# A change to a kernel

A Trainium2 kernel in Tile for eight cores. Each change is traced through the code before it is run; then its result is given, and at the end why.

## The inputs

From the reference program:

~~~python
kernel_name = 'mk_xattn_ffn_d1_seqx_r4_842b16'
~~~

The reference program's inputs, by name, type and shape, before any split over the cores:

~~~text
x: bfloat16 [8, 512, 256]
ctx_1024: bfloat16 [8, 512, 256]
L0_xattn_wq: bfloat16 [256, 256]
L0_xattn_bq: bfloat16 [256]
L0_xattn_wk: bfloat16 [256, 256]
L0_xattn_bk: bfloat16 [256]
L0_xattn_wv: bfloat16 [256, 256]
L0_xattn_bv: bfloat16 [256]
L0_xattn_wo: bfloat16 [256, 256]
L0_xattn_bo: bfloat16 [256]
L0_ffn_Wg: bfloat16 [256, 8]
L0_ffn_bg: bfloat16 [8]
L0_ffn_W1: bfloat16 [8, 256, 512]
L0_ffn_b1: bfloat16 [8, 512]
L0_ffn_W2: bfloat16 [8, 512, 256]
L0_ffn_b2: bfloat16 [8, 256]
~~~

## The kernel

This version passes the check below.

~~~python
import ml_dtypes
import numpy as np
import concourse.bass as bass
import concourse.tile as tile
from concourse import mybir
BF = mybir.dt.bfloat16
F32 = mybir.dt.float32
ACT = mybir.ActivationFunctionType
ALU = mybir.AluOpType
AX = mybir.AxisListType
ET = mybir.EngineType
NH, DH, D, T, E, HID = 16, 16, 256, 512, 8, 512
NC = 4
SAFE = 64.0
def input_shard_spec():
    ax = ("core_a", "core_b", "hbm")
    return {"x": (ax, None, None), "ctx_1024": (ax, None, None)}
def _consts():
    c = np.zeros((128, 128 + 128 + 128), np.float32)
    c[:, :128] = np.eye(128)
    for j in range(4):
        c[32 * j + 16, 128 + 32 * j : 128 + 32 * j + 32] = 1.0
        for g in range(4):
            c[32 * j : 32 * j + 16, 256 + 32 * g + j] = 1.0
    return c.astype(ml_dtypes.bfloat16)
def kernel(tc: tile.TileContext, ins: dict, outs: list) -> None:
    nc = tc.nc
    out = outs[0]
    consts_d = nc.inline_tensor(_consts(), name="kconsts")
    nc.scalar.preload_act_table_set("natural_log_exp_and_others")
    gd = [nc.dram_tensor(f"gdram{c}", [E, 128], BF) for c in range(NC)]
    with (
        tc.sbuf_pool(name="res", bufs=1) as res,
        tc.sbuf_pool(name="pt", bufs=6) as ptp,
        tc.sbuf_pool(name="wk", bufs=2) as wk,
        tc.psum_pool(name="ps", bufs=2) as ps,
        tc.manual_schedule(engines={ET.PE, ET.Activation}),
    ):
        def psS(dt=F32, shape=(128, 2, 512)):
            return ps.tile(list(shape), dt, tag="s", name="s", bufs=3)
        def psM(shape, dt=F32):
            return ps.tile(list(shape), dt, tag="m", name="m", bufs=2)
        x_sb = res.tile([128, 4, D], BF, name="x_sb")
        ctx_sb = res.tile([128, 4, D], BF, name="ctx_sb")
        w_sb = {k: res.tile([128, 2, D], BF, name="w_" + k) for k in "qkvo"}
        cst = res.tile([128, 384], BF, name="cst")
        b1r = res.tile([32, 128], BF, name="b1r")
        bqr = res.tile([4, 128], BF, name="bqr")
        bkr = res.tile([4, 128], BF, name="bkr")
        bv_bc = res.tile([128, D], BF, name="bv_bc")
        bg_bc = res.tile([128, E], BF, name="bg_bc")
        wg_sb = res.tile([128, 2, E], BF, name="wg_sb")
        b2_sb = res.tile([128, D], BF, name="b2_sb")
        w1_sb = res.tile([128, 2 * E, HID], BF, name="w1_sb")
        w2_sb = res.tile([128, 4 * E, D], BF, name="w2_sb")
        wqT = res.tile([128, 2, NH, 32], BF, name="wqT")
        wkT = res.tile([128, 2, NH, 32], BF, name="wkT")
        wvT = res.tile([128, 2, D], BF, name="wvT")
        wop = res.tile([128, 2, NH, 32], BF, name="wop")
        woT = res.tile([128, 4, D], BF, name="woT")
        vaug = res.tile([128, 4, NH, 32], BF, name="vaug")
        qT = res.tile([128, 4, T], BF, name="qT")
        kT = res.tile([128, 4, T], BF, name="kT")
        ident, sel, blk = cst[:, 0:128], cst[:, 128:256], cst[:, 256:384]
        xv = ins["x"][0].rearrange("(t p) d -> p t d", p=128)
        def wload(eng, k):
            eng.dma_start(out=w_sb[k][:], in_=ins["L0_xattn_w" + k].rearrange("(o p) i -> p o i", p=128))
        nc.gpsimd.memset(bqr[:], 0.0)
        nc.gpsimd.memset(bkr[:], 0.0)
        nc.gpsimd.memset(bkr[:].rearrange("g (j d) -> g j d", d=32)[:, :, 16:17], 1.0)
        nc.scalar.dma_start(out=x_sb[:, 0:1, :], in_=xv[:, 0:1, :])
        nc.sync.dma_start(out=cst[:], in_=consts_d[:, :])
        nc.sync.dma_start(out=ctx_sb[:], in_=ins["ctx_1024"][0].rearrange("(t p) d -> p t d", p=128))
        wload(nc.scalar, "k")
        wload(nc.sync, "q")
        nc.gpsimd.dma_start(out=bqr[:].rearrange("g (j d) -> g j d", d=32)[:, :, 0:16], in_=ins["L0_xattn_bq"].rearrange("(g j d) -> g j d", g=4, j=4))
        nc.gpsimd.dma_start(out=bkr[:].rearrange("g (j d) -> g j d", d=32)[:, :, 0:16], in_=ins["L0_xattn_bk"].rearrange("(g j d) -> g j d", g=4, j=4))
        wload(nc.scalar, "v")
        nc.sync.dma_start(out=x_sb[:, 1:4, :], in_=xv[:, 1:4, :])
        nc.gpsimd.dma_start(out=bv_bc[:], in_=ins["L0_xattn_bv"][:].partition_broadcast(128))
        nc.sync.dma_start(out=b1r[:], in_=ins["L0_ffn_b1"].rearrange("e (h p) -> (e h) p", p=128))
        wload(nc.sync, "o")
        nc.gpsimd.dma_start(out=bg_bc[:], in_=ins["L0_ffn_bg"][:].partition_broadcast(128))
        nc.sync.dma_start(out=wg_sb[:], in_=ins["L0_ffn_Wg"].rearrange("(k p) e -> p k e", p=128))
        w1v = ins["L0_ffn_W1"].rearrange("e (k p) h -> p (e k) h", p=128)
        w2v = ins["L0_ffn_W2"].rearrange("e (h p) d -> p (e h) d", p=128)
        for i in range(2):
            nc.sync.dma_start(out=w1_sb[:, 8 * i : 8 * i + 8, :], in_=w1v[:, 8 * i : 8 * i + 8, :])
        for i in range(2):
            nc.sync.dma_start(out=w2_sb[:, 16 * i : 16 * i + 16, :], in_=w2v[:, 16 * i : 16 * i + 16, :])
        cpw = res.tile([128, 8], F32, name="cpw")
        cex = res.tile([128, 8], F32, name="cex")
        iot = res.tile([128, E], F32, name="iot")
        onec = res.tile([128, 1], BF, name="onec")
        gTs = res.tile([128, NC, 128], BF, name="gTs")
        gpad = res.tile([128, NC, 128], BF, name="gpad")
        nc.vector.memset(wkT[:], 0.0)
        nc.vector.memset(cpw[:], -0.5)
        nc.gpsimd.memset(wqT[:], 0.0)
        nc.gpsimd.memset(vaug[:, :, :, 16:32], 1.0)
        nc.gpsimd.memset(wop[:], 0.0)
        nc.gpsimd.memset(cex[:], float(np.e))
        nc.gpsimd.memset(b2_sb[:], 0.0)
        nc.gpsimd.memset(gpad[:], 0.0)
        nc.gpsimd.memset(onec[:], 1.0)
        for e in range(E):
            nc.gpsimd.memset(iot[:, e : e + 1], float(e))
        nc.sync.dma_start(out=b2_sb[0:E, :], in_=ins["L0_ffn_b2"][:, :])
        def ln_rows(src, dst, tg):
            st = wk.tile([128, 6], F32, name="st" + tg)
            mv = wk.tile([128, 2], F32, name="mv" + tg)
            ve = wk.tile([128, 1], F32, name="ve" + tg)
            rs = wk.tile([128, 1], F32, name="rs" + tg)
            nc.vector.bn_stats(out=st[:], in_=src)
            nc.vector.bn_aggr(out=mv[:], in_=st[:])
            nc.vector.tensor_scalar(out=ve[:], in0=mv[:, 1:2], scalar1=1e-5, scalar2=None, op0=ALU.add)
            nc.gpsimd.tensor_tensor(out=rs[:], in0=ve[:], in1=cpw[:, 0:1], op=ALU.pow)
            nc.vector.tensor_scalar(out=dst, in0=src, scalar1=mv[:, 0:1], scalar2=rs[:, 0:1], op0=ALU.subtract, op1=ALU.mult)
        def wtrans(k, dst, eng):
            pt = psM((128, 2, D), BF)
            for kb in range(2):
                for o in range(2):
                    nc.tensor.transpose(pt[:, kb, o * 128 : (o + 1) * 128], w_sb[k][:, o, kb * 128 : (kb + 1) * 128], ident)
            if k in "qk":
                o_ap, i_ap = dst[:, :, :, 0:16], pt[:].rearrange("p k (h d) -> p k h d", d=16)
            else:
                o_ap, i_ap = dst[:], pt[:]
            if eng is nc.scalar:
                nc.scalar.copy(out=o_ap, in_=i_ap)
            else:
                nc.vector.tensor_copy(out=o_ap, in_=i_ap)
        xn = res.tile([128, 4, D], BF, name="xn")
        xnT = res.tile([128, 2, T], BF, name="xnT")
        ctxT = res.tile([128, 2, T], BF, name="ctxT")
        bT = res.tile([128, 40], F32, name="bT")
        wqv = wqT[:].rearrange("p k h d -> p k (h d)")
        wkv = wkT[:].rearrange("p k h d -> p k (h d)")
        def q_trans(c):
            pt = psM((128, 2, 128), BF)
            for k in range(2):
                nc.tensor.transpose(pt[:, k, :], xn[:, c, k * 128 : (k + 1) * 128], ident)
            nc.vector.tensor_copy(out=xnT[:, :, c * 128 : (c + 1) * 128], in_=pt[:])
        def q_proj(c):
            p_ = psM((128, 4, 128))
            for g in range(4):
                for kb in range(2):
                    nc.tensor.matmul(p_[:, g, :], lhsT=wqv[:, kb, g * 128 : (g + 1) * 128], rhs=xnT[:, kb, c * 128 : (c + 1) * 128], start=kb == 0, stop=kb == 1)
            nc.vector.tensor_tensor(
                out=qT[:, :, c * 128 : (c + 1) * 128], in0=p_[:],
                in1=bT[:, 32:36].rearrange("p (g o) -> p g o", o=1).to_broadcast([128, 4, 128]), op=ALU.add,
            )
        def k_proj(g, eng):
            p_ = psM((128, T))
            for kb in range(2):
                nc.tensor.matmul(p_[:], lhsT=wkv[:, kb, g * 128 : (g + 1) * 128], rhs=ctxT[:, kb, :], start=kb == 0, stop=kb == 1)
            if eng is nc.vector:
                nc.vector.tensor_scalar(out=kT[:, g, :], in0=p_[:], scalar1=bT[:, 36 + g : 37 + g], scalar2=None, op0=ALU.add)
            else:
                nc.scalar.activation(out=kT[:, g, :], in_=p_[:], func=ACT.Identity, bias=bT[:, 36 + g : 37 + g])
        def v_proj(t2):
            p_ = psM((128, 2, D))
            for ti in range(2):
                t = 2 * t2 + ti
                for kb in range(2):
                    nc.tensor.matmul(p_[:, ti, :], lhsT=ctxT[:, kb, t * 128 : (t + 1) * 128], rhs=wvT[:, kb, :], start=kb == 0, stop=kb == 1)
            nc.vector.tensor_tensor(
                out=vaug[:, 2 * t2 : 2 * t2 + 2, :, 0:16],
                in0=p_[:].rearrange("p t (h d) -> p t h d", d=16),
                in1=bv_bc[:].rearrange("p (o h d) -> p o h d", o=1, d=16).to_broadcast([128, 2, NH, DH]),
                op=ALU.add,
            )
        def bias_trans():
            bpt = psM((128, 40), BF)
            nc.tensor.transpose(bpt[:, 32:36], bqr[:], ident[0:4, 0:4])
            nc.tensor.transpose(bpt[:, 36:40], bkr[:], ident[0:4, 0:4])
            nc.tensor.transpose(bpt[:, 0:32], b1r[:], ident[0:32, 0:32])
            nc.vector.tensor_copy(out=bT[:], in_=bpt[:])
        def wo_prep():
            for o in range(2):
                pt = psM((128, 4, 128), BF)
                for g in range(4):
                    nc.tensor.transpose(pt[:, g, :], wop[:, o, 4 * g : 4 * g + 4, :].rearrange("p h d -> p (h d)"), ident)
                nc.vector.tensor_copy(out=woT[:, :, o * 128 : (o + 1) * 128], in_=pt[:])
            nc.sync.dma_start(out=woT[16:17, 0, :], in_=ins["L0_xattn_bo"].rearrange("(o d) -> o d", o=1))
        def S(i):
            c, g = divmod(i, 4)
            ss = [psS(), psS()]
            for kb in range(4):
                for j in range(4):
                    nc.tensor.matmul(
                        ss[j // 2][:, j % 2, kb * 128 : (kb + 1) * 128],
                        lhsT=kT[32 * j : 32 * j + 32, g, kb * 128 : (kb + 1) * 128],
                        rhs=qT[32 * j : 32 * j + 32, g, c * 128 : (c + 1) * 128],
                        start=True, stop=True,
                    )
            return ss
        def EXP(s_):
            pt = ptp.tile([128, 2, 4, 128], BF, name="pt")
            nc.scalar.activation(out=pt[:].rearrange("p a b q -> p a (b q)"), in_=s_[:], func=ACT.Exp, scale=0.25)
            return pt
        U = [res.tile([128, 4, 128], BF, name=f"U{c}") for c in range(NC)]
        def PV(i, pts):
            c, g = divmod(i, 4)
            pv = psM((128, 128))
            for kb in range(4):
                for j in range(4):
                    nc.tensor.matmul(
                        pv[32 * j : 32 * j + 32, :], lhsT=vaug[:, kb, 4 * g + j, :], rhs=pts[j // 2][:, j % 2, kb, :],
                        start=kb == 0, stop=kb == 3,
                    )
            nc.vector.tensor_copy(out=U[c][:, g, :], in_=pv[:])
        x1 = [res.tile([128, D], F32, name=f"x1_{c}") for c in range(NC)]
        xn2T = [res.tile([128, 2, 128], BF, name=f"xn2T{c}") for c in range(NC)]
        ha = [res.tile([128, E, 4, 128], BF, name=f"ha{c}") for c in range(NC)]
        G = [res.tile([128, E, 128], BF, name=f"G{c}") for c in range(NC)]
        attnT = [res.tile([128, 4, 128], BF, name=f"attnT{c}") for c in range(NC)]
        xn2 = [res.tile([128, D], BF, name=f"xn2_{c}") for c in range(NC)]
        def ch_sel(c):
            z = psM((128, 512))
            nc.tensor.matmul(z[:], lhsT=sel, rhs=U[c][:].rearrange("p g q -> p (g q)"), start=True, stop=True)
            rz = wk.tile([128, 512], BF, name="rz")
            with nc.allow_low_precision("softmax scale"):
                nc.vector.reciprocal(out=rz[:], in_=z[:])
            nc.vector.tensor_tensor(out=attnT[c][:].rearrange("p g q -> p (g q)"), in0=U[c][:].rearrange("p g q -> p (g q)"), in1=rz[:], op=ALU.mult)
        def ch_out(c):
            p_ = psM((128, D))
            for g in range(4):
                nc.tensor.matmul(p_[:], lhsT=attnT[c][:, g, :], rhs=woT[:, g, :], start=g == 0, stop=g == 3)
            nc.vector.tensor_tensor(out=x1[c][:], in0=p_[:], in1=x_sb[:, c, :], op=ALU.add)
            ln_rows(x1[c][:], xn2[c][:], "2")
        def ch_tr(c):
            pt = psM((128, 2, 128), BF)
            for k in range(2):
                nc.tensor.transpose(pt[:, k, :], xn2[c][:, k * 128 : (k + 1) * 128], ident)
            nc.vector.tensor_copy(out=xn2T[c][:], in_=pt[:])
        def ch_lg(c):
            lg = psM((128, E))
            for kb in range(2):
                nc.tensor.matmul(lg[:], lhsT=xn2T[c][:, kb, :], rhs=wg_sb[:, kb, :], start=kb == 0, stop=kb == 1)
            z = wk.tile([128, E], F32, name="z")
            nc.vector.tensor_tensor(out=z[:], in0=lg[:], in1=bg_bc[:], op=ALU.add)
            m8 = wk.tile([128, 8], F32, name="m8")
            ix = wk.tile([128, 8], mybir.dt.uint32, name="ix")
            nc.vector.max(out=m8[:], in_=z[:])
            nc.vector.max_index(out=ix[:], in_max=m8[:], in_values=z[:])
            P = nc.gpsimd
            zs = wk.tile([128, E], F32, name="zs")
            P.tensor_scalar(out=zs[:], in0=z[:], scalar1=m8[:, 0:1], scalar2=0.2, op0=ALU.subtract, op1=ALU.mult)
            pr = wk.tile([128, E], F32, name="pr")
            P.tensor_tensor(out=pr[:], in0=cex[:], in1=zs[:], op=ALU.pow)
            ixf = wk.tile([128, 2], F32, name="ixf")
            P.tensor_copy(out=ixf[:], in_=ix[:, 0:2])
            mk = wk.tile([128, E], F32, name="mk")
            mk2 = wk.tile([128, E], F32, name="mk2")
            P.tensor_scalar(out=mk[:], in0=iot[:], scalar1=ixf[:, 0:1], scalar2=None, op0=ALU.is_equal)
            P.tensor_scalar(out=mk2[:], in0=iot[:], scalar1=ixf[:, 1:2], scalar2=None, op0=ALU.is_equal)
            P.tensor_tensor(out=mk[:], in0=mk[:], in1=mk2[:], op=ALU.add)
            ssum = wk.tile([128, 1], F32, name="ssum")
            nc.vector.tensor_reduce(out=ssum[:], in_=pr[:], axis=AX.X, op=ALU.add)
            pm = wk.tile([128, E], F32, name="pm")
            P.tensor_tensor(out=pm[:], in0=pr[:], in1=mk[:], op=ALU.mult)
            den = wk.tile([128, 1], F32, name="den")
            nc.vector.tensor_reduce(out=den[:], in_=pm[:], axis=AX.X, op=ALU.add)
            nc.vector.scalar_tensor_tensor(out=den[:], in0=ssum[:], scalar=1e-9, in1=den[:], op0=ALU.mult, op1=ALU.add)
            nc.vector.reciprocal(out=den[:], in_=den[:])
            nc.vector.tensor_scalar(out=gpad[:, c, 0:E], in0=pm[:], scalar1=den[:, 0:1], scalar2=None, op0=ALU.mult)
        def ch_gt(c):
            gp = psM((128, 128), BF)
            nc.tensor.transpose(gp[:], gpad[:, c, :], ident)
            nc.vector.tensor_copy(out=gTs[:, c, :], in_=gp[:])
            nc.sync.dma_start(out=gd[c][:, :], in_=gTs[0:E, c, :])
            nc.sync.dma_start(out=G[c][:], in_=gd[c][:, :].partition_broadcast(128))
        def w1_unit(c, e, pool):
            hp = pool((128, 4, 128)) if pool is psM else psS()[:, 0, :].rearrange("p (h q) -> p h q", h=4)
            for hb in range(4):
                for kb in range(2):
                    nc.tensor.matmul(hp[:, hb, :], lhsT=w1_sb[:, 2 * e + kb, hb * 128 : (hb + 1) * 128], rhs=xn2T[c][:, kb, :], start=kb == 0, stop=kb == 1)
            nc.vector.tensor_tensor(
                out=ha[c][:, e], in0=hp[:] if pool is psM else hp,
                in1=bT[:, 4 * e : 4 * e + 4].rearrange("p (h o) -> p h o", o=1).to_broadcast([128, 4, 128]), op=ALU.add,
            )
        sq = res.tile([128, 2, 4, T], BF, name="sq")
        def guard_sq():
            nc.gpsimd.tensor_tensor(out=sq[:, 1], in0=kT[:], in1=kT[:], op=ALU.mult)
            nc.gpsimd.tensor_tensor(out=sq[:, 0], in0=qT[:], in1=qT[:], op=ALU.mult)
        mxt = res.tile([128, 2], F32, name="mxt")
        def guard_n2(i):
            n2 = psM((128, T))
            for g in range(4):
                nc.tensor.matmul(n2[32 * g : 32 * g + 32, :], lhsT=blk[:, 32 * g : 32 * g + 32], rhs=sq[:, i, g, :], start=True, stop=True)
            nc.vector.tensor_reduce(out=mxt[:, i : i + 1], in_=n2[:], axis=AX.X, op=ALU.max)
        fi = res.tile([1, 1], mybir.dt.int32, name="fi")
        def guard_flag():
            fl = res.tile([128, 1], BF, name="fl")
            nc.vector.tensor_scalar(out=fl[:], in0=mxt[:, 0:1], scalar1=mxt[:, 1:2], scalar2=float((4 * SAFE) ** 2), op0=ALU.mult, op1=ALU.is_gt)
            fp = psM((1, 1))
            nc.tensor.matmul(fp[:], lhsT=fl[:], rhs=onec[:], start=True, stop=True)
            nc.vector.tensor_copy(out=fi[:], in_=fp[:])
        wtrans("k", wkT, nc.scalar)
        for t2 in range(2):
            pt = psS(BF, (128, 2, 256))
            for k in range(2):
                for b in range(2):
                    nc.tensor.transpose(pt[:, k, b * 128 : (b + 1) * 128], ctx_sb[:, 2 * t2 + b, k * 128 : (k + 1) * 128], ident)
            if t2 == 0:
                nc.scalar.copy(out=ctxT[:, :, 0:256], in_=pt[:])
            else:
                nc.vector.tensor_copy(out=ctxT[:, :, 256:512], in_=pt[:])
        ln_rows(x_sb[:, 0, :], xn[:, 0, :], "1")
        wtrans("q", wqT, nc.scalar)
        bias_trans()
        q_trans(0)
        k_proj(0, nc.scalar)
        q_proj(0)
        nxt = S(0)
        wtrans("v", wvT, nc.vector)
        k_proj(1, nc.vector)
        for c in range(1, 4):
            ln_rows(x_sb[:, c, :], xn[:, c, :], "1")
        nc.gpsimd.tensor_copy(out=wop[:, :, :, 0:16], in_=w_sb["o"][:].rearrange("p o (h d) -> p o h d", d=16))
        body = {}
        def at(i, *fs):
            body.setdefault(i, []).extend(fs)
        at(0, lambda: v_proj(0), lambda: v_proj(1), lambda: k_proj(2, nc.vector))
        at(1, lambda: k_proj(3, nc.vector), lambda: q_trans(1))
        at(2, lambda: q_proj(1), lambda: q_trans(2))
        at(3, lambda: q_proj(2), lambda: q_trans(3), lambda: q_proj(3))
        at(4, lambda: wo_prep())
        at(6, lambda: guard_n2(1))
        at(9, lambda: guard_n2(0))
        at(10, lambda: guard_flag())
        spec = []
        def att(i, *fs):
            spec.append((i, fs))
        for c in range(3):
            b = 4 * c + 4
            att(b, lambda c=c: ch_sel(c))
            att(b + 1, lambda c=c: ch_out(c))
            att(b + 3, lambda c=c: ch_tr(c), lambda c=c: ch_lg(c))
            att(b + 5, lambda c=c: ch_gt(c))
        w1s = {}
        order = [(c, e) for c in range(4) for e in range(8)]
        n_in = 0
        for b in range(7, 16):
            w1s[b] = order[n_in : n_in + 2]
            n_in += 2
        def attention(nxt, fillers):
            prev = None
            for i in range(16):
                p0 = EXP(nxt[0])
                n2 = S(i + 1) if i < 15 else None
                p1 = EXP(nxt[1])
                w = list(w1s.get(i, []))
                if prev is not None:
                    PV(i - 1, prev)
                if fillers:
                    for f in body.get(i, []):
                        f()
                if w and i % 4 == 0:
                    w1_unit(*w.pop(0), psM)
                for b, fs in spec:
                    if b == i:
                        for f in fs:
                            f()
                for ce in w:
                    w1_unit(*ce, psM)
                if i == 4 and fillers:
                    guard_sq()
                prev, nxt = (p0, p1), n2
            PV(15, prev)
        attention(nxt, True)
        flag = nc.values_load(fi[0:1, 0:1], min_val=0, max_val=128)
        with tc.If(flag > 0):
            mneg = res.tile([128, 4, 4, 4], F32, name="mneg")
            mnb = res.tile([128, 4, 4, 4], BF, name="mnb")
            for qb in range(4):
                for g in range(4):
                    for j in range(4):
                        p_ = psM((128, T))
                        nc.tensor.matmul(
                            p_[:], lhsT=qT[32 * j : 32 * j + 32, g, qb * 128 : (qb + 1) * 128],
                            rhs=kT[32 * j : 32 * j + 32, g, :], start=True, stop=True,
                        )
                        nc.vector.tensor_reduce(out=mneg[:, qb, j, g : g + 1], in_=p_[:], axis=AX.X, op=ALU.max)
            nc.vector.tensor_scalar(out=mnb[:], in0=mneg[:], scalar1=-1.0, scalar2=None, op0=ALU.mult)
            for j in range(4):
                p_ = psM((4, T), BF)
                for qb in range(4):
                    nc.tensor.transpose(p_[:, qb * 128 : (qb + 1) * 128], mnb[:, qb, j, :], ident)
                mT = wk.tile([4, T], BF, name="mT")
                nc.vector.tensor_copy(out=mT[:], in_=p_[:])
                for g in range(4):
                    nc.sync.dma_start(out=qT[32 * j + 16 : 32 * j + 17, g, :], in_=mT[g : g + 1, :])
            attention(S(0), False)
        rest = order[n_in:]
        done = 0
        rg = [list(range(8))]
        every = [res.tile([128, 8, D], BF, name=f"every{c}") for c in range(NC)]
        mine = [res.tile([128, D], BF, name=f"mine{c}") for c in range(NC)]
        def gelu(c, e2):
            hT = ptp.tile([128, 2, 4, 128], BF, name="hT")
            nc.scalar.activation(out=hT[:].rearrange("p a b q -> p (a b q)"), in_=ha[c][:, 2 * e2 : 2 * e2 + 2].rearrange("p a b q -> p (a b q)"), func=ACT.Gelu)
            hg = ptp.tile([128, 2, 4, 128], BF, name="hg")
            for a in range(2):
                eng = nc.gpsimd if (a == 1 and e2 % 4 != 3) else nc.vector
                eng.tensor_tensor(
                    out=hg[:, a], in0=hT[:, a],
                    in1=G[c][:, 2 * e2 + a, :].rearrange("p (o q) -> p o q", o=1).to_broadcast([128, 4, 128]), op=ALU.mult,
                )
            return hg
        ys = {}
        def w2(c, e2, hg):
            if e2 == 0:
                ys[c] = psS()[:, 0, 0:D]
                nc.tensor.matmul(ys[c], lhsT=gTs[:, c, :], rhs=b2_sb[:], start=True, stop=False)
            for a in range(2):
                for hb in range(4):
                    nc.tensor.matmul(ys[c], lhsT=hg[:, a, hb, :], rhs=w2_sb[:, 4 * (2 * e2 + a) + hb, :], start=False, stop=(e2 == 3 and a == 1 and hb == 3))
        def fin(c):
            nc.vector.tensor_tensor(out=mine[c][:], in0=ys[c], in1=x1[c][:], op=ALU.add)
            with tc.collective(replica_groups=rg, shared_outs=[every[c][:]], sems=1) as cc:
                (recv,) = cc.sems
                inc = cc.remote_dma_broadcast_einops(every[c][:], mine[c][:], remote_sem=recv, repeat="R p f -> S p R f")
                cc.wait_inc(recv, inc, acquire=[every[c][:]])
            nc.sync.dma_start(out=out[:, c * 128 : (c + 1) * 128, :].rearrange("r p d -> p r d"), in_=every[c][:])
        hgs = {(c, e2): gelu(c, e2) for c in range(2) for e2 in range(0)}
        rest2 = [x for x in rest if x[0] == 2]
        rest3 = [x for x in rest if x[0] == 3]
        w1_unit(*rest2[0], psM)
        ch_sel(3)
        for ce in rest2[1:2]:
            w1_unit(*ce, psM)
        ch_out(3)
        for ce in rest2[2:6]:
            w1_unit(*ce, psM)
        ch_tr(3)
        ch_lg(3)
        seq = [(c, e2) for c in range(NC) for e2 in range(4)]
        r3 = list(rest3)
        for n, (c, e2) in enumerate(seq):
            hg = gelu(c, e2)
            w2(c, e2, hg)
            if n == 2:
                ch_gt(2)
            if n >= 1 and r3:
                w1_unit(*r3.pop(0), psM)
            if n == 4:
                ch_gt(3)
            if e2 == 3:
                fin(c)
~~~

## The check

Each version is built for the chip and then run in the instruction-level simulator with its race detector on. The run must end, and the outputs must be finite and agree with the reference within bounds. A version can fail by a data race, a semaphore race, a deadlock, NaN or inf, wrong values, a read of memory that it has not written, or a refusal by the build. The simulator fills memory that was never written with NaN and refuses most reads of bytes that still belong to an earlier tile. Tile gives a tile its slot at its first write; tiles of one tag take their slots in the order in which the code first writes them, while other ready work may be reordered; a deadlock over slots is found when the kernel is built.

## Change 1, to the kernel above

~~~diff
--- before.py
+++ after.py
@@ -16,12 +16,11 @@
     ax = ("core_a", "core_b", "hbm")
     return {"x": (ax, None, None), "ctx_1024": (ax, None, None)}
 def _consts():
-    c = np.zeros((128, 128 + 128 + 128), np.float32)
+    c = np.zeros((128, 128 + 128), np.float32)
     c[:, :128] = np.eye(128)
     for j in range(4):
-        c[32 * j + 16, 128 + 32 * j : 128 + 32 * j + 32] = 1.0
         for g in range(4):
-            c[32 * j : 32 * j + 16, 256 + 32 * g + j] = 1.0
+            c[32 * j : 32 * j + 16, 128 + 32 * g + j] = 1.0
     return c.astype(ml_dtypes.bfloat16)
 def kernel(tc: tile.TileContext, ins: dict, outs: list) -> None:
     nc = tc.nc
@@ -34,7 +33,7 @@
         tc.sbuf_pool(name="pt", bufs=6) as ptp,
         tc.sbuf_pool(name="wk", bufs=2) as wk,
         tc.psum_pool(name="ps", bufs=2) as ps,
-        tc.manual_schedule(engines={ET.PE, ET.Activation}),
+        tc.manual_schedule(engines={ET.PE, ET.Activation, ET.DVE, ET.Pool}),
     ):
         def psS(dt=F32, shape=(128, 2, 512)):
             return ps.tile(list(shape), dt, tag="s", name="s", bufs=3)
@@ -43,7 +42,7 @@
         x_sb = res.tile([128, 4, D], BF, name="x_sb")
         ctx_sb = res.tile([128, 4, D], BF, name="ctx_sb")
         w_sb = {k: res.tile([128, 2, D], BF, name="w_" + k) for k in "qkvo"}
-        cst = res.tile([128, 384], BF, name="cst")
+        cst = res.tile([128, 256], BF, name="cst")
         b1r = res.tile([32, 128], BF, name="b1r")
         bqr = res.tile([4, 128], BF, name="bqr")
         bkr = res.tile([4, 128], BF, name="bkr")
@@ -56,12 +55,12 @@
         wqT = res.tile([128, 2, NH, 32], BF, name="wqT")
         wkT = res.tile([128, 2, NH, 32], BF, name="wkT")
         wvT = res.tile([128, 2, D], BF, name="wvT")
-        wop = res.tile([128, 2, NH, 32], BF, name="wop")
-        woT = res.tile([128, 4, D], BF, name="woT")
+        woT = res.tile([128, 2, D], BF, name="woT")
+        bo_bc = res.tile([128, D], BF, name="bo_bc")
         vaug = res.tile([128, 4, NH, 32], BF, name="vaug")
         qT = res.tile([128, 4, T], BF, name="qT")
         kT = res.tile([128, 4, T], BF, name="kT")
-        ident, sel, blk = cst[:, 0:128], cst[:, 128:256], cst[:, 256:384]
+        ident, blk = cst[:, 0:128], cst[:, 128:256]
         xv = ins["x"][0].rearrange("(t p) d -> p t d", p=128)
         def wload(eng, k):
             eng.dma_start(out=w_sb[k][:], in_=ins["L0_xattn_w" + k].rearrange("(o p) i -> p o i", p=128))
@@ -80,6 +79,7 @@
         nc.gpsimd.dma_start(out=bv_bc[:], in_=ins["L0_xattn_bv"][:].partition_broadcast(128))
         nc.sync.dma_start(out=b1r[:], in_=ins["L0_ffn_b1"].rearrange("e (h p) -> (e h) p", p=128))
         wload(nc.sync, "o")
+        nc.gpsimd.dma_start(out=bo_bc[:], in_=ins["L0_xattn_bo"][:].partition_broadcast(128))
         nc.gpsimd.dma_start(out=bg_bc[:], in_=ins["L0_ffn_bg"][:].partition_broadcast(128))
         nc.sync.dma_start(out=wg_sb[:], in_=ins["L0_ffn_Wg"].rearrange("(k p) e -> p k e", p=128))
         w1v = ins["L0_ffn_W1"].rearrange("e (k p) h -> p (e k) h", p=128)
@@ -95,59 +95,68 @@
         gTs = res.tile([128, NC, 128], BF, name="gTs")
         gpad = res.tile([128, NC, 128], BF, name="gpad")
         nc.vector.memset(wkT[:], 0.0)
-        nc.vector.memset(cpw[:], -0.5)
-        nc.gpsimd.memset(wqT[:], 0.0)
+        nc.vector.memset(wqT[:], 0.0)
+        nc.vector.memset(b2_sb[:], 0.0)
         nc.gpsimd.memset(vaug[:, :, :, 16:32], 1.0)
-        nc.gpsimd.memset(wop[:], 0.0)
+        nc.gpsimd.memset(cpw[:], -0.5)
         nc.gpsimd.memset(cex[:], float(np.e))
-        nc.gpsimd.memset(b2_sb[:], 0.0)
         nc.gpsimd.memset(gpad[:], 0.0)
         nc.gpsimd.memset(onec[:], 1.0)
         for e in range(E):
             nc.gpsimd.memset(iot[:, e : e + 1], float(e))
         nc.sync.dma_start(out=b2_sb[0:E, :], in_=ins["L0_ffn_b2"][:, :])
-        def ln_rows(src, dst, tg):
-            st = wk.tile([128, 6], F32, name="st" + tg)
-            mv = wk.tile([128, 2], F32, name="mv" + tg)
-            ve = wk.tile([128, 1], F32, name="ve" + tg)
-            rs = wk.tile([128, 1], F32, name="rs" + tg)
-            nc.vector.bn_stats(out=st[:], in_=src)
-            nc.vector.bn_aggr(out=mv[:], in_=st[:])
-            nc.vector.tensor_scalar(out=ve[:], in0=mv[:, 1:2], scalar1=1e-5, scalar2=None, op0=ALU.add)
-            nc.gpsimd.tensor_tensor(out=rs[:], in0=ve[:], in1=cpw[:, 0:1], op=ALU.pow)
-            nc.vector.tensor_scalar(out=dst, in0=src, scalar1=mv[:, 0:1], scalar2=rs[:, 0:1], op0=ALU.subtract, op1=ALU.mult)
+        xn = res.tile([128, 4, D], BF, name="xn")
+        xnT = res.tile([128, 2, T], BF, name="xnT")
+        ctxT = res.tile([128, 2, T], BF, name="ctxT")
+        bT = res.tile([128, 40], F32, name="bT")
+        xb = res.tile([128, 4, D], F32, name="xb")
+        wqv = wqT[:].rearrange("p k h d -> p k (h d)")
+        wkv = wkT[:].rearrange("p k h d -> p k (h d)")
+        def evac(eng, o, i):
+            if eng is nc.scalar:
+                nc.scalar.copy(out=o, in_=i)
+            else:
+                nc.vector.tensor_copy(out=o, in_=i)
+        def ln1(lo, hi):
+            n = hi - lo
+            st = wk.tile([128, n, 6], F32, name=f"st1_{lo}")
+            mv = wk.tile([128, n, 2], F32, name=f"mv1_{lo}")
+            ve = wk.tile([128, n], F32, name=f"ve1_{lo}")
+            rs = wk.tile([128, n], F32, name=f"rs1_{lo}")
+            for b in range(n):
+                nc.vector.bn_stats(out=st[:, b, :], in_=x_sb[:, lo + b, :])
+            for b in range(n):
+                nc.vector.bn_aggr(out=mv[:, b, :], in_=st[:, b, :])
+            nc.vector.tensor_scalar(out=ve[:], in0=mv[:, :, 1], scalar1=1e-5, scalar2=None, op0=ALU.add)
+            nc.scalar.activation(out=rs[:], in_=ve[:], func=ACT.Ln)
+            nc.scalar.activation(out=rs[:], in_=rs[:], func=ACT.Exp, scale=-0.5)
+            def apply():
+                for b in range(n):
+                    nc.vector.tensor_scalar(out=xn[:, lo + b, :], in0=x_sb[:, lo + b, :], scalar1=mv[:, b, 0:1], scalar2=rs[:, b : b + 1], op0=ALU.subtract, op1=ALU.mult)
+            return apply
         def wtrans(k, dst, eng):
             pt = psM((128, 2, D), BF)
             for kb in range(2):
                 for o in range(2):
                     nc.tensor.transpose(pt[:, kb, o * 128 : (o + 1) * 128], w_sb[k][:, o, kb * 128 : (kb + 1) * 128], ident)
             if k in "qk":
-                o_ap, i_ap = dst[:, :, :, 0:16], pt[:].rearrange("p k (h d) -> p k h d", d=16)
+                evac(eng, dst[:, :, :, 0:16], pt[:].rearrange("p k (h d) -> p k h d", d=16))
             else:
-                o_ap, i_ap = dst[:], pt[:]
-            if eng is nc.scalar:
-                nc.scalar.copy(out=o_ap, in_=i_ap)
-            else:
-                nc.vector.tensor_copy(out=o_ap, in_=i_ap)
-        xn = res.tile([128, 4, D], BF, name="xn")
-        xnT = res.tile([128, 2, T], BF, name="xnT")
-        ctxT = res.tile([128, 2, T], BF, name="ctxT")
-        bT = res.tile([128, 40], F32, name="bT")
-        wqv = wqT[:].rearrange("p k h d -> p k (h d)")
-        wkv = wkT[:].rearrange("p k h d -> p k (h d)")
+                evac(eng, dst[:], pt[:])
         def q_trans(c):
             pt = psM((128, 2, 128), BF)
             for k in range(2):
                 nc.tensor.transpose(pt[:, k, :], xn[:, c, k * 128 : (k + 1) * 128], ident)
             nc.vector.tensor_copy(out=xnT[:, :, c * 128 : (c + 1) * 128], in_=pt[:])
-        def q_proj(c):
-            p_ = psM((128, 4, 128))
-            for g in range(4):
+        def q_proj(c, gs=(0, 1, 2, 3)):
+            n = len(gs)
+            p_ = psM((128, n, 128))
+            for i, g in enumerate(gs):
                 for kb in range(2):
-                    nc.tensor.matmul(p_[:, g, :], lhsT=wqv[:, kb, g * 128 : (g + 1) * 128], rhs=xnT[:, kb, c * 128 : (c + 1) * 128], start=kb == 0, stop=kb == 1)
+                    nc.tensor.matmul(p_[:, i, :], lhsT=wqv[:, kb, g * 128 : (g + 1) * 128], rhs=xnT[:, kb, c * 128 : (c + 1) * 128], start=kb == 0, stop=kb == 1)
             nc.vector.tensor_tensor(
-                out=qT[:, :, c * 128 : (c + 1) * 128], in0=p_[:],
-                in1=bT[:, 32:36].rearrange("p (g o) -> p g o", o=1).to_broadcast([128, 4, 128]), op=ALU.add,
+                out=qT[:, gs[0] : gs[0] + n, c * 128 : (c + 1) * 128], in0=p_[:],
+                in1=bT[:, 32 + gs[0] : 32 + gs[0] + n].rearrange("p (g o) -> p g o", o=1).to_broadcast([128, n, 128]), op=ALU.add,
             )
         def k_proj(g, eng):
             p_ = psM((128, T))
@@ -175,13 +184,6 @@
             nc.tensor.transpose(bpt[:, 36:40], bkr[:], ident[0:4, 0:4])
             nc.tensor.transpose(bpt[:, 0:32], b1r[:], ident[0:32, 0:32])
             nc.vector.tensor_copy(out=bT[:], in_=bpt[:])
-        def wo_prep():
-            for o in range(2):
-                pt = psM((128, 4, 128), BF)
-                for g in range(4):
-                    nc.tensor.transpose(pt[:, g, :], wop[:, o, 4 * g : 4 * g + 4, :].rearrange("p h d -> p (h d)"), ident)
-                nc.vector.tensor_copy(out=woT[:, :, o * 128 : (o + 1) * 128], in_=pt[:])
-            nc.sync.dma_start(out=woT[16:17, 0, :], in_=ins["L0_xattn_bo"].rearrange("(o d) -> o d", o=1))
         def S(i):
             c, g = divmod(i, 4)
             ss = [psS(), psS()]
@@ -209,25 +211,46 @@
                         start=kb == 0, stop=kb == 3,
                     )
             nc.vector.tensor_copy(out=U[c][:, g, :], in_=pv[:])
-        x1 = [res.tile([128, D], F32, name=f"x1_{c}") for c in range(NC)]
-        xn2T = [res.tile([128, 2, 128], BF, name=f"xn2T{c}") for c in range(NC)]
-        ha = [res.tile([128, E, 4, 128], BF, name=f"ha{c}") for c in range(NC)]
-        G = [res.tile([128, E, 128], BF, name=f"G{c}") for c in range(NC)]
-        attnT = [res.tile([128, 4, 128], BF, name=f"attnT{c}") for c in range(NC)]
-        xn2 = [res.tile([128, D], BF, name=f"xn2_{c}") for c in range(NC)]
-        def ch_sel(c):
-            z = psM((128, 512))
-            nc.tensor.matmul(z[:], lhsT=sel, rhs=U[c][:].rearrange("p g q -> p (g q)"), start=True, stop=True)
-            rz = wk.tile([128, 512], BF, name="rz")
-            with nc.allow_low_precision("softmax scale"):
-                nc.vector.reciprocal(out=rz[:], in_=z[:])
-            nc.vector.tensor_tensor(out=attnT[c][:].rearrange("p g q -> p (g q)"), in0=U[c][:].rearrange("p g q -> p (g q)"), in1=rz[:], op=ALU.mult)
+        def tiles(shape, dt, nm):
+            return [res.tile(shape, dt, name=f"{nm}{c}") for c in range(NC)]
+        x1 = tiles([128, D], F32, "x1_")
+        xn2T = tiles([128, 2, 128], BF, "xn2T")
+        ha = tiles([128, E, 4, 128], BF, "ha")
+        G = tiles([128, E, 128], BF, "G")
+        attn = tiles([128, D], BF, "attn")
+        attnT = tiles([128, 2, 128], BF, "attnT")
+        xn2 = tiles([128, D], BF, "xn2_")
+        pmT = tiles([128, E], F32, "pm")
+        dens = tiles([128, 4], F32, "den")
+        def ch_nat(c):
+            un = psM((128, 4, 4, 32), BF)
+            for g in range(4):
+                nc.tensor.transpose(un[:, g].rearrange("p j d -> p (j d)"), U[c][:, g, :], ident)
+            rc = wk.tile([128, 4, 4], F32, name="rc")
+            nc.vector.reciprocal(out=rc[:], in_=un[:, :, :, 16])
+            nc.vector.tensor_tensor(
+                out=attn[c][:].rearrange("p (g j d) -> p g j d", g=4, d=16), in0=un[:, :, :, 0:16],
+                in1=rc[:].rearrange("p g (j o) -> p g j o", o=1).to_broadcast([128, 4, 4, 16]), op=ALU.mult,
+            )
+        def ch_at(c):
+            pt = psM((128, 2, 128), BF)
+            for k in range(2):
+                nc.tensor.transpose(pt[:, k, :], attn[c][:, k * 128 : (k + 1) * 128], ident)
+            nc.vector.tensor_copy(out=attnT[c][:], in_=pt[:])
         def ch_out(c):
             p_ = psM((128, D))
-            for g in range(4):
-                nc.tensor.matmul(p_[:], lhsT=attnT[c][:, g, :], rhs=woT[:, g, :], start=g == 0, stop=g == 3)
-            nc.vector.tensor_tensor(out=x1[c][:], in0=p_[:], in1=x_sb[:, c, :], op=ALU.add)
-            ln_rows(x1[c][:], xn2[c][:], "2")
+            for k in range(2):
+                nc.tensor.matmul(p_[:], lhsT=attnT[c][:, k, :], rhs=woT[:, k, :], start=k == 0, stop=k == 1)
+            nc.vector.tensor_tensor(out=x1[c][:], in0=p_[:], in1=xb[:, c, :], op=ALU.add)
+            st = wk.tile([128, 6], F32, name="st2")
+            mv = wk.tile([128, 2], F32, name="mv2")
+            ve = wk.tile([128, 1], F32, name="ve2")
+            rs = wk.tile([128, 1], F32, name="rs2")
+            nc.vector.bn_stats(out=st[:], in_=x1[c][:])
+            nc.vector.bn_aggr(out=mv[:], in_=st[:])
+            nc.gpsimd.tensor_scalar(out=ve[:], in0=mv[:, 1:2], scalar1=1e-5, scalar2=None, op0=ALU.add)
+            nc.gpsimd.tensor_tensor(out=rs[:], in0=ve[:], in1=cpw[:, 0:1], op=ALU.pow)
+            nc.gpsimd.tensor_scalar(out=xn2[c][:], in0=x1[c][:], scalar1=mv[:, 0:1], scalar2=rs[:, 0:1], op0=ALU.subtract, op1=ALU.mult)
         def ch_tr(c):
             pt = psM((128, 2, 128), BF)
             for k in range(2):
@@ -255,89 +278,99 @@
             P.tensor_scalar(out=mk[:], in0=iot[:], scalar1=ixf[:, 0:1], scalar2=None, op0=ALU.is_equal)
             P.tensor_scalar(out=mk2[:], in0=iot[:], scalar1=ixf[:, 1:2], scalar2=None, op0=ALU.is_equal)
             P.tensor_tensor(out=mk[:], in0=mk[:], in1=mk2[:], op=ALU.add)
-            ssum = wk.tile([128, 1], F32, name="ssum")
-            nc.vector.tensor_reduce(out=ssum[:], in_=pr[:], axis=AX.X, op=ALU.add)
-            pm = wk.tile([128, E], F32, name="pm")
-            P.tensor_tensor(out=pm[:], in0=pr[:], in1=mk[:], op=ALU.mult)
-            den = wk.tile([128, 1], F32, name="den")
-            nc.vector.tensor_reduce(out=den[:], in_=pm[:], axis=AX.X, op=ALU.add)
-            nc.vector.scalar_tensor_tensor(out=den[:], in0=ssum[:], scalar=1e-9, in1=den[:], op0=ALU.mult, op1=ALU.add)
-            nc.vector.reciprocal(out=den[:], in_=den[:])
-            nc.vector.tensor_scalar(out=gpad[:, c, 0:E], in0=pm[:], scalar1=den[:, 0:1], scalar2=None, op0=ALU.mult)
+            P.tensor_tensor(out=pmT[c][:], in0=pr[:], in1=mk[:], op=ALU.mult)
+            def gates():
+                d = dens[c]
+                nc.vector.tensor_reduce(out=d[:, 0:1], in_=pr[:], axis=AX.X, op=ALU.add)
+                nc.vector.tensor_reduce(out=d[:, 1:2], in_=pmT[c][:], axis=AX.X, op=ALU.add)
+                nc.vector.scalar_tensor_tensor(out=d[:, 2:3], in0=d[:, 0:1], scalar=1e-9, in1=d[:, 1:2], op0=ALU.mult, op1=ALU.add)
+                nc.vector.reciprocal(out=d[:, 3:4], in_=d[:, 2:3])
+                nc.gpsimd.tensor_scalar(out=gpad[:, c, 0:E], in0=pmT[c][:], scalar1=d[:, 3:4], scalar2=None, op0=ALU.mult)
+            return gates
         def ch_gt(c):
             gp = psM((128, 128), BF)
             nc.tensor.transpose(gp[:], gpad[:, c, :], ident)
             nc.vector.tensor_copy(out=gTs[:, c, :], in_=gp[:])
             nc.sync.dma_start(out=gd[c][:, :], in_=gTs[0:E, c, :])
             nc.sync.dma_start(out=G[c][:], in_=gd[c][:, :].partition_broadcast(128))
-        def w1_unit(c, e, pool):
-            hp = pool((128, 4, 128)) if pool is psM else psS()[:, 0, :].rearrange("p (h q) -> p h q", h=4)
+        def w1_unit(c, e):
+            hp = psM((128, 4, 128))
             for hb in range(4):
                 for kb in range(2):
                     nc.tensor.matmul(hp[:, hb, :], lhsT=w1_sb[:, 2 * e + kb, hb * 128 : (hb + 1) * 128], rhs=xn2T[c][:, kb, :], start=kb == 0, stop=kb == 1)
             nc.vector.tensor_tensor(
-                out=ha[c][:, e], in0=hp[:] if pool is psM else hp,
+                out=ha[c][:, e], in0=hp[:],
                 in1=bT[:, 4 * e : 4 * e + 4].rearrange("p (h o) -> p h o", o=1).to_broadcast([128, 4, 128]), op=ALU.add,
             )
         sq = res.tile([128, 2, 4, T], BF, name="sq")
-        def guard_sq():
-            nc.gpsimd.tensor_tensor(out=sq[:, 1], in0=kT[:], in1=kT[:], op=ALU.mult)
-            nc.gpsimd.tensor_tensor(out=sq[:, 0], in0=qT[:], in1=qT[:], op=ALU.mult)
         mxt = res.tile([128, 2], F32, name="mxt")
+        fi = res.tile([1, 1], mybir.dt.int32, name="fi")
+        def guard_sqk(g):
+            nc.gpsimd.tensor_tensor(out=sq[:, 1, g, :], in0=kT[:, g, :], in1=kT[:, g, :], op=ALU.mult)
+        def guard_sqq(c):
+            s_ = slice(c * 128, c * 128 + 128)
+            nc.gpsimd.tensor_tensor(out=sq[:, 0, :, s_], in0=qT[:, :, s_], in1=qT[:, :, s_], op=ALU.mult)
         def guard_n2(i):
             n2 = psM((128, T))
             for g in range(4):
                 nc.tensor.matmul(n2[32 * g : 32 * g + 32, :], lhsT=blk[:, 32 * g : 32 * g + 32], rhs=sq[:, i, g, :], start=True, stop=True)
             nc.vector.tensor_reduce(out=mxt[:, i : i + 1], in_=n2[:], axis=AX.X, op=ALU.max)
-        fi = res.tile([1, 1], mybir.dt.int32, name="fi")
         def guard_flag():
             fl = res.tile([128, 1], BF, name="fl")
             nc.vector.tensor_scalar(out=fl[:], in0=mxt[:, 0:1], scalar1=mxt[:, 1:2], scalar2=float((4 * SAFE) ** 2), op0=ALU.mult, op1=ALU.is_gt)
             fp = psM((1, 1))
             nc.tensor.matmul(fp[:], lhsT=fl[:], rhs=onec[:], start=True, stop=True)
             nc.vector.tensor_copy(out=fi[:], in_=fp[:])
-        wtrans("k", wkT, nc.scalar)
+        ap0 = ln1(0, 1)
         for t2 in range(2):
             pt = psS(BF, (128, 2, 256))
             for k in range(2):
                 for b in range(2):
                     nc.tensor.transpose(pt[:, k, b * 128 : (b + 1) * 128], ctx_sb[:, 2 * t2 + b, k * 128 : (k + 1) * 128], ident)
             if t2 == 0:
-                nc.scalar.copy(out=ctxT[:, :, 0:256], in_=pt[:])
+                evac(nc.scalar, ctxT[:, :, 0:256], pt[:])
             else:
-                nc.vector.tensor_copy(out=ctxT[:, :, 256:512], in_=pt[:])
-        ln_rows(x_sb[:, 0, :], xn[:, 0, :], "1")
-        wtrans("q", wqT, nc.scalar)
+                ap0()
+                evac(nc.vector, ctxT[:, :, 256:512], pt[:])
+        wtrans("k", wkT, nc.scalar)
+        q_trans(0)
+        wtrans("q", wqT, nc.vector)
         bias_trans()
-        q_trans(0)
         k_proj(0, nc.scalar)
-        q_proj(0)
+        q_proj(0, (0,))
         nxt = S(0)
+        k_proj(1, nc.scalar)
+        q_proj(0, (1, 2, 3))
+        ap1 = ln1(1, 4)
         wtrans("v", wvT, nc.vector)
-        k_proj(1, nc.vector)
-        for c in range(1, 4):
-            ln_rows(x_sb[:, c, :], xn[:, c, :], "1")
-        nc.gpsimd.tensor_copy(out=wop[:, :, :, 0:16], in_=w_sb["o"][:].rearrange("p o (h d) -> p o h d", d=16))
         body = {}
         def at(i, *fs):
             body.setdefault(i, []).extend(fs)
-        at(0, lambda: v_proj(0), lambda: v_proj(1), lambda: k_proj(2, nc.vector))
-        at(1, lambda: k_proj(3, nc.vector), lambda: q_trans(1))
-        at(2, lambda: q_proj(1), lambda: q_trans(2))
-        at(3, lambda: q_proj(2), lambda: q_trans(3), lambda: q_proj(3))
-        at(4, lambda: wo_prep())
-        at(6, lambda: guard_n2(1))
-        at(9, lambda: guard_n2(0))
-        at(10, lambda: guard_flag())
-        spec = []
-        def att(i, *fs):
-            spec.append((i, fs))
+        at(0, lambda: v_proj(0), lambda: k_proj(2, nc.vector), lambda: guard_sqk(0), lambda: guard_sqk(1))
+        at(1, lambda: v_proj(1), ap1, lambda: k_proj(3, nc.vector), lambda: guard_sqk(2), lambda: guard_sqk(3), lambda: guard_sqq(0))
+        at(2, lambda: q_trans(1), lambda: q_trans(2), lambda: q_proj(1))
+        at(2, lambda: nc.gpsimd.tensor_tensor(out=xb[:], in0=x_sb[:], in1=bo_bc[:].rearrange("p (o d) -> p o d", o=1).to_broadcast([128, 4, D]), op=ALU.add))
+        at(3, lambda: q_trans(3), lambda: q_proj(2), lambda: q_proj(3), lambda: guard_sqq(1), lambda: guard_sqq(2))
+        at(4, lambda: guard_n2(1), lambda: wtrans("o", woT, nc.vector))
+        at(6, lambda: guard_sqq(3))
+        at(8, lambda: guard_n2(0))
+        at(9, lambda: guard_flag())
+        gfn = {}
+        def lg_(c):
+            gfn[c] = ch_lg(c)
+        chain = {}
+        def ch(b, pos, f):
+            chain.setdefault(b, ([], [], []))[pos].append(f)
         for c in range(3):
             b = 4 * c + 4
-            att(b, lambda c=c: ch_sel(c))
-            att(b + 1, lambda c=c: ch_out(c))
-            att(b + 3, lambda c=c: ch_tr(c), lambda c=c: ch_lg(c))
-            att(b + 5, lambda c=c: ch_gt(c))
+            ch(b, 1, lambda c=c: ch_nat(c))
+            ch(b + 1, 0, lambda c=c: ch_at(c))
+            ch(b + 1, 1, lambda c=c: ch_out(c))
+            ch(b + 2, 2, lambda c=c: ch_tr(c))
+            ch(b + 3, 0, lambda c=c: lg_(c))
+            if c < 2:
+                ch(b + 5, 0, lambda c=c: gfn[c]())
+                ch(b + 6, 0, lambda c=c: ch_gt(c))
         w1s = {}
         order = [(c, e) for c in range(4) for e in range(8)]
         n_in = 0
@@ -350,24 +383,26 @@
                 p0 = EXP(nxt[0])
                 n2 = S(i + 1) if i < 15 else None
                 p1 = EXP(nxt[1])
-                w = list(w1s.get(i, []))
                 if prev is not None:
                     PV(i - 1, prev)
+                w = list(w1s.get(i, []))
+                pos = chain.get(i, ([], [], []))
+                for f in pos[0]:
+                    f()
+                if w:
+                    w1_unit(*w[0])
+                for f in pos[1]:
+                    f()
+                if w:
+                    w1_unit(*w[1])
+                for f in pos[2]:
+                    f()
                 if fillers:
                     for f in body.get(i, []):
                         f()
-                if w and i % 4 == 0:
-                    w1_unit(*w.pop(0), psM)
-                for b, fs in spec:
-                    if b == i:
-                        for f in fs:
-                            f()
-                for ce in w:
-                    w1_unit(*ce, psM)
-                if i == 4 and fillers:
-                    guard_sq()
                 prev, nxt = (p0, p1), n2
             PV(15, prev)
+            ch_nat(3)
         attention(nxt, True)
         flag = nc.values_load(fi[0:1, 0:1], min_val=0, max_val=128)
         with tc.If(flag > 0):
@@ -392,24 +427,28 @@
                 for g in range(4):
                     nc.sync.dma_start(out=qT[32 * j + 16 : 32 * j + 17, g, :], in_=mT[g : g + 1, :])
             attention(S(0), False)
-        rest = order[n_in:]
-        done = 0
+            gfn[2]()
         rg = [list(range(8))]
         every = [res.tile([128, 8, D], BF, name=f"every{c}") for c in range(NC)]
         mine = [res.tile([128, D], BF, name=f"mine{c}") for c in range(NC)]
+        seq = [(c, e2) for c in range(NC) for e2 in range(4)]
+        hgs, hts, ys = {}, {}, {}
         def gelu(c, e2):
             hT = ptp.tile([128, 2, 4, 128], BF, name="hT")
             nc.scalar.activation(out=hT[:].rearrange("p a b q -> p (a b q)"), in_=ha[c][:, 2 * e2 : 2 * e2 + 2].rearrange("p a b q -> p (a b q)"), func=ACT.Gelu)
+            hts[c, e2] = hT
+        def gmul(c, e2):
+            hT = hts[c, e2]
             hg = ptp.tile([128, 2, 4, 128], BF, name="hg")
             for a in range(2):
-                eng = nc.gpsimd if (a == 1 and e2 % 4 != 3) else nc.vector
+                eng = nc.gpsimd if (a == 1 and e2 != 3) else nc.vector
                 eng.tensor_tensor(
                     out=hg[:, a], in0=hT[:, a],
                     in1=G[c][:, 2 * e2 + a, :].rearrange("p (o q) -> p o q", o=1).to_broadcast([128, 4, 128]), op=ALU.mult,
                 )
-            return hg
-        ys = {}
-        def w2(c, e2, hg):
+            hgs[c, e2] = hg
+        def w2(c, e2):
+            hg = hgs[c, e2]
             if e2 == 0:
                 ys[c] = psS()[:, 0, 0:D]
                 nc.tensor.matmul(ys[c], lhsT=gTs[:, c, :], rhs=b2_sb[:], start=True, stop=False)
@@ -423,28 +462,36 @@
                 inc = cc.remote_dma_broadcast_einops(every[c][:], mine[c][:], remote_sem=recv, repeat="R p f -> S p R f")
                 cc.wait_inc(recv, inc, acquire=[every[c][:]])
             nc.sync.dma_start(out=out[:, c * 128 : (c + 1) * 128, :].rearrange("r p d -> p r d"), in_=every[c][:])
-        hgs = {(c, e2): gelu(c, e2) for c in range(2) for e2 in range(0)}
-        rest2 = [x for x in rest if x[0] == 2]
-        rest3 = [x for x in rest if x[0] == 3]
-        w1_unit(*rest2[0], psM)
-        ch_sel(3)
-        for ce in rest2[1:2]:
-            w1_unit(*ce, psM)
+        rest = order[n_in:]
+        r2 = [x for x in rest if x[0] == 2]
+        r3 = [x for x in rest if x[0] == 3]
+        for n in range(3):
+            gelu(*seq[n])
+        w1_unit(*r2.pop(0))
+        gfn[2]()
+        ch_at(3)
+        w1_unit(*r2.pop(0))
         ch_out(3)
-        for ce in rest2[2:6]:
-            w1_unit(*ce, psM)
+        w1_unit(*r2.pop(0))
+        ch_gt(2)
+        gmul(*seq[0])
+        w1_unit(*r2.pop(0))
         ch_tr(3)
-        ch_lg(3)
-        seq = [(c, e2) for c in range(NC) for e2 in range(4)]
-        r3 = list(rest3)
+        gmul(*seq[1])
+        w1_unit(*r2.pop(0))
+        lg_(3)
+        w1_unit(*r2.pop(0))
         for n, (c, e2) in enumerate(seq):
-            hg = gelu(c, e2)
-            w2(c, e2, hg)
-            if n == 2:
-                ch_gt(2)
-            if n >= 1 and r3:
-                w1_unit(*r3.pop(0), psM)
-            if n == 4:
+            if n + 3 < 16:
+                gelu(*seq[n + 3])
+            if n + 2 < 16:
+                gmul(*seq[n + 2])
+            w2(c, e2)
+            if n == 1:
+                gfn[3]()
+            if r3 and n >= 1:
+                w1_unit(*r3.pop(0))
+            if n == 3:
                 ch_gt(3)
             if e2 == 3:
                 fin(c)
~~~

### Trace

**Step 1. Hunks, in order.**
- `_consts`, `cst`: 384 columns become 256; `sel` goes, and `blk` is now `cst[:, 128:256]`.
- `manual_schedule`: DVE and Pool join PE and Activation, so their traced order is kept.
- `wop` goes; `woT` becomes [128, 2, D]; `bo_bc` is added with a Pool DMA.
- Memsets change engine: `wqT`, `b2_sb` on Vector, `cpw` on GpSimd.
- `ln_rows` becomes `ln1(lo, hi)` with a delayed `apply`; `xb` and `evac` are new.
- `q_proj` takes a group list `gs`; `wo_prep` goes.
- `ch_sel` becomes `ch_nat` and `ch_at`; `ch_out` has two contraction blocks.
- `ch_lg` returns a closure `gates`; `pm` and `den` become resident, while `pr` stays in `wk` with two slots.
- The guard squares are split by group and query block.
- Prologue, `body` and `chain` tables are reordered; in particular `v_proj(1)` moves.
- `attention`: PV, then chain and w1 units, then `body`; `ch_nat(3)` at the end.
- Inside the If: `gfn[2]()`. The tail pipelines `gelu`, `gmul`, `w2`.

**Step 2. Constants and the output weight.** `blk` was at columns 256 and is now at 128, and `_consts` writes `128 + 32 * g + j`; these agree. `wtrans("o", woT, ...)` takes the `else` branch and fills [128, 2, 256]: row i of block kb holds the weights of input kb*128+i. `attn` is laid out `(g j d)` with d=16, which is the natural head order, and `attnT` block k covers the same 128 inputs. It is issued in trip 4, and `ch_out(0)` comes in trip 5. The removed bias row is replaced by `xb = x_sb + bo_bc`, written in trip 2.

**Step 3. `ch_nat`: are its operands legal and written?** `un` is bf16, 4*4*32*2 = 1024 bytes, within one 2 KiB bank. The transposes put unit-step 128-element runs there. Column 16 of each head holds the sum, because `vaug[:, :, :, 16:32]` is memset to 1.0. The multiply has one PSUM input (`un`) and one SBUF input (`rc`), which the Trainium skill's PSUM page permits: at most one tensor input of a VectorE instruction from PSUM. The source `U[c]` has all 128 partitions written by the four j of PV. Operands are legal; U's values depend on `vaug`, taken up in Step 6.

**Step 4. Scores: does each S find its q and k?** S(0) needs `kT[:, 0]` and `qT[:, 0, 0:128]`; `k_proj(0)` and `q_proj(0, (0,))` precede it. S(1) in trip 0 needs group 1: `k_proj(1, nc.scalar)` and `q_proj(0, (1, 2, 3))` precede `attention`. S(2) in trip 1 needs `k_proj(2)`, from body 0. S(3) in trip 2 needs `k_proj(3)`, from body 1. S(4) in trip 3 needs `q_proj(1)`, from body 2. S(8) in trip 7 and S(12) in trip 11 need `q_proj(2)` and `q_proj(3)`, from body 3. Every producer is traced one trip or more earlier.

**Step 5. Slots under the kept order.** Can S wait on its own consumer? Tag `s` has three slots: two hold `nxt`, the third takes `ss[0]`, and `ss[1]` needs the slot of `nxt[0]`, whose `EXP` is already traced before `S(i + 1)`. Tag `m` tiles are each evacuated before the second next one. In the tail `hT` is at most three or four ahead and `hg` three, against six. No backward edge is found.

**Step 6. Values: does each PV find its v?** `PV` loops `for kb in range(4)` and reads `lhsT=vaug[:, kb, 4 * g + j, :]`, all 32 columns. `v_proj(t2)` writes `vaug[:, 2 * t2 : 2 * t2 + 2, :, 0:16]`, so `v_proj(0)` covers kb 0 and 1, and `v_proj(1)` covers kb 2 and 3. The only other writer is the memset of columns 16:32.

Trip 0: `prev` is None, so there is no PV; body 0 runs `v_proj(0)` and not `v_proj(1)`. Trip 1: `EXP`, `S(2)`, `EXP`, then `PV(i - 1, prev)` = PV(0), then chain (empty) and only afterwards body 1, whose first entry is `lambda: v_proj(1)`. At PV(0), kb=2, j=0, the stationary operand is `vaug[:, 2, 0, 0:32]`, and its columns 0:16 have no earlier writer.

Could Tile move the projection ahead? Dependencies follow traced order, so the later write of `vaug` becomes a write-after-read behind PV(0). PE order is manual as well: the matmuls of `v_proj(1)` are issued behind PV(0). Nothing closes this. The read of 16 columns for each of four heads, in each of blocks 2 and 3, is of never-written bytes on every run. Before the change both `v_proj` calls were in body 0, which made the order sound.

Trip 2 runs PV(1) after body 1, so PV(1) to PV(15) are good. Only group 0 of query block 0 is hit: `U[0][:, 0, :]`.

**Step 7. `gfn[2]` across the If.** The traced If body calls `attention(S(0), False)`, whose trip 15 runs `lg_(2)` and rebinds `gfn[2]` to a closure over a new `pr`. The call `gfn[2]()` after the If therefore reads the `pr` that is written only inside it. With the flag at 0, those bytes hold an earlier `pr`. It feeds only `d[:, 0:1]` times 1e-9, so the numbers barely move, but it reads a slot still holding another tile's data. It comes later than PV(0).

**Step 8. Remaining places.** `ln1` writes `ve`, then Ln and Exp in place in `rs`, with `ap1` in body 1 ahead of `q_trans(1)` in body 2. The guards: `guard_sqk(3)` is in body 1 and `guard_n2(1)` in body 4; `guard_sqq(3)` is in body 6 and `guard_n2(0)` in body 8. `gpad` is memset whole before its eight columns are replaced.

**Step 9. Weighing.** The certain fault that is met first is PV(0) reading `vaug` blocks 2 and 3 before `v_proj(1)` writes them; the stale `pr` after the If is second. The NaN fill makes E the other possible label, but the cause is a read of unwritten SBUF. The forecast is a failure by that read.

Verdict before the run: it reads memory that it has not written, or goes out of bounds (chance of passing: 3 in 100).

### Result

The version read memory that it had not written, or went out of bounds.

~~~text
concourse.bass_interp.WorkerFailure: Worker process crashed during simulation: 1 (exit code 1), 2 (exit code 1), 3 (exit code 1), 4 (exit code 1), 5 (exit code 1), 6 (exit code 1), 7 (exit code 1), 8 (exit code 1)
Worker 1 raised RuntimeError: Attempt to read data for sbuf tensor vaug_130 (id: 27) accessed memory that's partially uninitialized
(The other workers' errors are in this exception's `raised`, and on stderr.)
~~~

## Trying a fix

Step 6 found it: `vaug_130`, refused on workers 1 to 8, is `vaug`, whose blocks 2 and 3 PV(0) reads before `v_proj(1)`. That call returns to body 0. Step 7's stale `pr` is mended too, by making `pr` resident like `pmT`.

~~~diff
--- before.py
+++ after.py
@@ -222,4 +222,5 @@
         xn2 = tiles([128, D], BF, "xn2_")
         pmT = tiles([128, E], F32, "pm")
+        prT = tiles([128, E], F32, "pr")
         dens = tiles([128, 4], F32, "den")
         def ch_nat(c):
@@ -270,5 +271,5 @@
             zs = wk.tile([128, E], F32, name="zs")
             P.tensor_scalar(out=zs[:], in0=z[:], scalar1=m8[:, 0:1], scalar2=0.2, op0=ALU.subtract, op1=ALU.mult)
-            pr = wk.tile([128, E], F32, name="pr")
+            pr = prT[c]
             P.tensor_tensor(out=pr[:], in0=cex[:], in1=zs[:], op=ALU.pow)
             ixf = wk.tile([128, 2], F32, name="ixf")
@@ -347,6 +348,6 @@
         def at(i, *fs):
             body.setdefault(i, []).extend(fs)
-        at(0, lambda: v_proj(0), lambda: k_proj(2, nc.vector), lambda: guard_sqk(0), lambda: guard_sqk(1))
-        at(1, lambda: v_proj(1), ap1, lambda: k_proj(3, nc.vector), lambda: guard_sqk(2), lambda: guard_sqk(3), lambda: guard_sqq(0))
+        at(0, lambda: v_proj(0), lambda: v_proj(1), lambda: k_proj(2, nc.vector), lambda: guard_sqk(0), lambda: guard_sqk(1))
+        at(1, ap1, lambda: k_proj(3, nc.vector), lambda: guard_sqk(2), lambda: guard_sqk(3), lambda: guard_sqq(0))
         at(2, lambda: q_trans(1), lambda: q_trans(2), lambda: q_proj(1))
         at(2, lambda: nc.gpsimd.tensor_tensor(out=xb[:], in0=x_sb[:], in1=bo_bc[:].rearrange("p (o d) -> p o d", o=1).to_broadcast([128, 4, D]), op=ALU.add))
~~~

Both `v_proj` calls now precede PV(0) in PE and Vector order. `gfn[2]()` after the If reads `prT[2]`, written in the main pass and rewritten only if the If runs. Four resident tiles of 32 bytes per partition replace two slots, far within SBUF. Each `m` tile is still evacuated before the next but one, so no slot cycle appears. What remains is a fault hidden behind the first, in the tail or the If. Chance of passing: 86 in 100.

The patched version passed the check.

The pass confirms the order of `v_proj(1)` before PV(0) and the forecast's lack of a slot cycle; the patched version was not run on a chip. All eight workers crashed, but the lines print only worker 1's refusal of `vaug_130`; that the other seven were refused at the same tile is likely, not shown. It is a cure. It gives up one move of the change, `v_proj(1)` in body 1. The resident `pr` was in the same run, so that hunk is not proven alone. The `gfn[2]()` inside the If is now redundant, since the call after it recomputes the same gates, and could go.

## Why change 1 failed

A matmul's read of SBUF bytes that no earlier instruction has written is refused, and Tile's dependencies follow traced order, so a write traced later cannot serve the read. Before the change, body 0 held both `v_proj` calls, and trip 0 has no PV; that alone kept every block of `vaug` ahead of its first reader.

A chip would be harmed too (not run): by the code, PV(0) would multiply whatever bytes lay in `vaug`, and group 0 of query block 0 would be wrong.

The trace in hindsight. Step 6 decided it: the place of body 1 behind PV(0) in trip 1 was the whole matter. The result settles that the read is refused before any NaN reaches an output.

The second fault, of step 7, was not reached by the failing run. By the code, the later `gfn[2]()` reads the `pr` tile that only the If body writes, in one of two `wk` slots, so with the flag at 0 it would read what an earlier `pr` left there (not run); the printed lines do not settle which earlier tile that is. The patched version does not have it: `pr = prT[c]` is a resident tile per block, and block 2's is written by the first attention on both paths.

To carry over. When filler work is moved to a later trip of a software-pipelined loop, check where in the trip the fillers stand against the consumer: here the list of trip 1 runs after PV(0), so every `vaug` block that PV(0) reads must be produced in trip 0 or before it, or in trip 1 ahead of PV(0).
